# A change to a kernel

A Trainium2 kernel in raw Bass. Each change is traced through the code before it is run; then its result is given, and at the end why.

## The inputs

From the reference program:

~~~python
kernel_name = 'mk_decoder_postln_d4_seqx_r4_2b7e84'
~~~

The reference program's inputs, by name, type and shape:

~~~text
x: float32 [4, 512, 512]
ctx_512: float32 [4, 512, 128]
L0_attn_slope_rate: float32 [16, 1, 1]
L0_attn_W_qkvu: float32 [2048, 512]
L0_attn_W_out: float32 [512, 512]
L0_ffn_gate_w: float32 [512, 8]
L0_ffn_up_w: float32 [512, 2048]
L0_ffn_down_w: float32 [2048, 512]
L0_ffn_expert_weight: float32 [512, 512]
L0_ffn_ln_gamma: float32 [512]
L0_ffn_ln_beta: float32 [512]
L1_attn_qkv_w: float32 [16, 48]
L1_attn_conv_w0: float32 [8, 1, 3, 3]
L1_attn_conv_b0: float32 [8]
L1_attn_conv_w1: float32 [8, 1, 3, 3]
L1_attn_conv_b1: float32 [8]
L1_attn_proj_w: float32 [16, 16]
L1_attn_proj_b: float32 [16]
L1_attn_ln_w: float32 [16]
L1_attn_ln_b: float32 [16]
L1_xattn_Wq: float32 [128, 128]
L1_xattn_Wk: float32 [128, 128]
L1_xattn_gamma_raw: float32 []
L1_ffn_w_gate: float32 [2048, 512]
L1_ffn_w_up: float32 [2048, 512]
L1_ffn_w_down: float32 [512, 2048]
L2_attn_WQ_w: float32 [512, 512]
L2_attn_WQ_b: float32 [512]
L2_attn_WK_w: float32 [512, 512]
L2_attn_WK_b: float32 [512]
L2_attn_WV_w: float32 [512, 512]
L2_attn_WV_b: float32 [512]
L2_attn_WO_w: float32 [512, 512]
L2_attn_WO_b: float32 [512]
L2_xattn_Wq: float32 [512, 512]
L2_xattn_Wkv_expand: float32 [1024, 128]
L2_xattn_Wout: float32 [512, 512]
L2_ffn_gate_weight: float32 [64, 512]
L2_ffn_w_gate: float32 [64, 512, 192]
L2_ffn_w_up: float32 [64, 512, 192]
L2_ffn_w_down: float32 [64, 192, 512]
L3_attn_Wq: float32 [512, 512]
L3_attn_bq: float32 [512]
L3_attn_Wk: float32 [512, 512]
L3_attn_bk: float32 [512]
L3_attn_Wv: float32 [512, 512]
L3_attn_bv: float32 [512]
L3_attn_Wc: float32 [512, 512]
L3_attn_bc: float32 [512]
L3_xattn_W_k: float32 [128, 128]
L3_xattn_b_k: float32 [128]
L3_xattn_ln_gamma: float32 [512]
L3_xattn_ln_beta: float32 [512]
L3_ffn_w1: float32 [2048, 512]
L3_ffn_b1: float32 [2048]
L3_ffn_w2: float32 [512, 2048]
L3_ffn_b2: float32 [512]
~~~

## The kernel

This version passes the check below. Parts that the changes do not touch are left out, as marked.

~~~python
import numpy as np
import concourse.bass as bass
from concourse import mybir
F32 = mybir.dt.float32
BF16 = mybir.dt.bfloat16
F32R = mybir.dt.float32r
U32 = mybir.dt.uint32
I32 = mybir.dt.int32
ALU = mybir.AluOpType
ACT = mybir.ActivationFunctionType
AX = mybir.AxisListType
P = 128
NT = 16
# ... lines 14 to 17 left out
NE = 64
# ... lines 19 to 21 left out
class Engine:
# ... lines 23 to 28 left out
    def done(self, *key):
        self.n += 1
        for kk in ((), key):
            self.counted[self.name, self.stage, kk] = self.n
        return self.sems[self.stage], 1
# ... lines 34 to 38 left out
    def wait_ge(self, other, *key, stage=None):
        if key and type(key[-1]) is int and key[-1] < 0:
            return
        at = other.value(key, stage or other.stage)
        if at is None:
            assert not key or self.counted.get("first"), (self.name, other.name, key, stage)
            return
        sem, n = at
        if self.met.get(sem.name, 0) < n:
            self.met[sem.name] = n
            self.queue.wait_ge(sem, n)
# ... lines 50 to 55 left out
class Transfers:
# ... lines 57 to 59 left out
    def value(self, key, stage):
        at = self.counted.get(("dma", stage, key))
        return at and (self.sems[at[0]], at[1])
    def start(self, by, out, in_, *key, **kw):
        i, turn = self.n % len(self.sems), self.n // len(self.sems)
        self.n += 1
        if turn:
            if by.met.get(self.sems[i].name, 0) < 16 * turn:
                by.met[self.sems[i].name] = 16 * turn
                by.queue.wait_ge(self.sems[i], 16 * turn)
        by.queue.dma_start(out, in_, **kw).then_inc(self.sems[i], 16)
        self.counted["dma", self.stage, key] = i, 16 * turn + 16
class Banks:
    def __init__(self, k, aps):
        self.k, self.aps, self.n, self.by, self.at = k, aps, 0, [()] * len(aps), {}
    def take(self, *key, by):
        i = self.n % len(self.aps)
        self.n += 1
        for engine, *what in self.by[i]:
            self.k.pe.wait_ge(engine, *what)
        self.by[i], self.at[key] = by, i
        return self.aps[i]
    def of(self, *key):
        return self.aps[self.at[key]]
# ... lines 84 to 89 left out
def quad(ap):
    return ap.rearrange("p (k n) -> p k n", k=4)
def rows(ap):
    return ap.rearrange("(k p) n -> p k n", p=P)
class K:
    def __init__(self, nc, ins, out, counted):
        self.nc, self.ins, self.out = nc, ins, out
# ... lines 97 to 100 left out
        self.sp = Engine(nc, "sp", nc.sync, counted)
        self.dma = Transfers(nc, 24, counted)
        self.W = 51800
        self.arena_at = (nc.sbuf_base + 31) // 32 * 32
        self.arena = nc.alloc_sbuf_tensor("arena", [P, self.W], F32)
        self.ps = nc.alloc_psum_tensor("ps", [P, 8, 512], F32)
        self.off = 0
        self.nr = 0
        self.stages = []
    def alloc(self, shape, dt=F32):
        n = int(np.prod(shape))
        words = (n + 1) // 2 if dt == BF16 else n
        o = self.off = (self.off + 7) // 8 * 8
        self.off += words
        assert self.off <= self.W, f"sbuf {self.off}"
        return self.view(o, shape, dt)
# ... lines 117 to 122 left out
    def view(self, o, shape, dt=F32):
        n = int(np.prod(shape))
        a = self.arena[:, o:o + (n if dt != BF16 else n // 2)]
        return self.shaped(a.bitcast(dt) if dt != F32 else a, shape)
# ... lines 127 to 134 left out
    def bank(self, i, n=1):
# ... lines 136 to 153 left out
        self.dma.stage = label
        self.stages.append(label)
    def mm(self, out, lhsT, rhs, start, stop):
        return self.nc.tensor.matmul(out, lhsT, rhs, start=start, stop=stop, skip_group_check=True)
    def tr(self, out, in_):
        ident = self.idb if in_.dtype == BF16 else self.idf
        n = in_.shape[0]
        return self.nc.tensor.transpose(out, in_, ident[0:n, 0:n])
    def start(self):
        nc, dma, sp, dve, pool = self.nc, self.dma, self.sp, self.dve, self.pool
        self.X = self.alloc([NT, D])
        self.idf = self.alloc([P])
        self.idb = self.alloc([P], BF16)
        self.mq = self.alloc([P], BF16)
        self.mk = self.alloc([P], BF16)
        self.nhalf = self.alloc([32])
        self.st = self.alloc([4, 8])
        self.mv = self.alloc([4, 4])
        self.zb = [self.alloc([D]) for _ in range(4)]
        self.thr = self.alloc([NT])
        self.bsc = self.alloc([8])
        self.mex, self.mrow = self.alloc([2, 3]), self.alloc([2])
        self.base = self.off
        for e in (self.pe, self.act, dve, pool):
            e.begin("start")
        dma.stage = "start"
        self.stages.append("start")
        tmp = self.view(self.base, [3, P])
        dma.start(sp, self.idf, self.ins["c_ident"], "ident")
        dma.start(sp, tmp, self.ins["c_masks"], "masks")
        self.load_x(0)
        dve.wait_ge(dma, "masks")
        nc.vector.tensor_copy(self.idb, tmp[:, 0, :]).then_inc(*dve.done("idb"))
        nc.vector.tensor_copy(self.mq, tmp[:, 1, :]).then_inc(*dve.done("mq"))
        nc.vector.tensor_copy(self.mk, tmp[:, 2, :]).then_inc(*dve.done("mk"))
        nc.gpsimd.memset(self.nhalf, -0.5).then_inc(*pool.done("nhalf"))
# ... lines 190 to 197 left out
    def norm_rstd(self, i):
        nc, dve, pool, n = self.nc, self.dve, self.pool, i % 4
        pool.wait_ge(dve, "var", i)
        nc.gpsimd.tensor_scalar(self.mv[:, n, 2:3], self.mv[:, n, 1:2], 1e-5, 1.0, ALU.add, ALU.mult).then_inc(
            *pool.done("vareps", i))
        pool.wait_ge(pool, "vareps", i)
        nc.gpsimd.tensor_tensor(self.mv[:, n, 3:4], self.mv[:, n, 2:3], self.nhalf[:, 0:1], ALU.pow).then_inc(
            *pool.done("rstd", i))
# ... lines 206 to 210 left out
    def norm(self, i, last=NT - 1):
        self.norm_stats(i)
        if i:
            self.norm_x(i - 1)
        if i == last:
            self.norm_x(i)
# ... lines 217 to 231 left out
    pe, act, dve, dma = k.pe, k.act, k.dve, k.dma
# ... lines 233 to 280 left out
                nc.vector.tensor_copy(k.thr[:, n:n + 1], k.tm8[:, 0:1]).then_inc(*dve.done("thr", n))
            yield
def advance(part, steps):
    for _ in range(steps):
# ... lines 285 to 291 left out
    sp, dve, dma = k.sp, k.dve, k.dma
# ... lines 293 to 317 left out
    nc, dve, dma = k.nc, k.dve, k.dma
# ... lines 319 to 347 left out
def l0_attn(k):
    nc, ins, pe, act, dve, pool, sp, dma = k.nc, k.ins, k.pe, k.act, k.dve, k.pool, k.sp, k.dma
    k.stage("l0attn")
    k.off = k.base
    WQ, WO = k.alloc([4, 2048]), k.alloc([4, 512])
# ... lines 353 to 355 left out
    R, S4, OB = k.banks(0, 3), k.banks(3, 4), k.banks(7, 1)
# ... lines 357 to 368 left out
    LAGS = (0, 1, 2, 3, 4)
# ... lines 370 to 581 left out
def l0_xattn(k):
    nc, ins, pe, act, dve, pool, sp, dma = k.nc, k.ins, k.pe, k.act, k.dve, k.pool, k.sp, k.dma
    k.stage("l0xattn")
    k.off = k.base
# ... lines 586 to 604 left out
        for t4 in range(4):
# ... lines 606 to 649 left out
    def tensor():
        for what, i, j in order():
            b = i // 4
            if what == "prep2":
                bb = S1.take("kt", i, j, by=((act, "ks", i, j),))[:, 0, :].bitcast(BF16).rearrange("p (h n) -> p h n", n=P)
# ... lines 655 to 658 left out
            elif what == "qt":
                s1 = S1.take("qt", i, j, by=((act, "q", i, 2 * j + 1),))
                pe.wait_ge(pool, "qparts", i)
                for u in range(2):
                    bb = s1[:, u, :].bitcast(BF16).rearrange("p (h n) -> p h n", n=P)
# ... lines 664 to 674 left out
            elif what == "maxrows":
                bb = S1.take("mr", i, by=((dve, "mr", i),))[:, 0, 0:64].bitcast(BF16)
                pe.wait_ge(dve, "ms", i)
                k.tr(bb[0:96, :], ms).then_inc(*pe.done("mr", i))
            elif what == "second":
                v, t4 = tile(j)
                bb = S2.take("s2", i, j, by=((act, "p", i, j),))
# ... lines 682 to 696 left out
            elif what == "back":
                bb = quad(S1.take("ott", i, j, by=((dve, "oa", i, j),))[:, 0, :])
# ... lines 699 to 702 left out
    def scalar():
        for what, i, j in order():
            if what == "prep2":
# ... lines 706 to 708 left out
                bb = S1.of("kt", i, j)[:, 0, :].bitcast(BF16).rearrange("p (h n) -> p h n", n=P)
                act.wait_ge(pool, "kst0")
                nc.scalar.activation(KS[i % 2][:, :, j * P:j * P + P], bb, ACT.Copy).then_inc(*act.done("ks", i, j))
            elif what == "qt":
                s1 = S1.of("qt", i, j)
                for u in range(2):
# ... lines 715 to 717 left out
                    bb = s1[:, u, :].bitcast(BF16).rearrange("p (h n) -> p h n", n=P)
# ... lines 719 to 735 left out
        for what, i, j in order():
# ... lines 737 to 785 left out
        for what, i, j in order():
# ... lines 787 to 821 left out
def l0_ffn(k):
    nc, ins, pe, act, dve, pool, sp, dma = k.nc, k.ins, k.pe, k.act, k.dve, k.pool, k.sp, k.dma
    k.stage("l0ffn")
    k.off = k.base
# ... lines 826 to 836 left out
    YB, H, R = k.banks(0, 4).aps, k.banks(4, 2), k.banks(6, 2)
    k.ring = R
    def order():
        for t4 in range(4):
# ... lines 841 to 877 left out
        for what, n in order():
# ... lines 879 to 915 left out
    def scalar():
        for what, n in order():
# ... lines 918 to 932 left out
            elif what == "gate":
                act.wait_ge(pe, "e", n)
                act.wait_ge(dve, "scale", n)
                act.wait_ge(dve, "y", n - 4)
                nc.scalar.activation(ES[n % 4], R.of("e", n), ACT.Copy, scale=sm[:, n, 8:9]).then_inc(*act.done("e", n))
    def vector():
        for what, n in order():
            if what == "finish":
# ... lines 941 to 945 left out
                nc.vector.bn_stats(sm[:, n, 9:15], YS[n % 3]).then_inc(*dve.done("ybn", n))
                dve.wait_ge(dve, "ybn", n)
                nc.vector.bn_aggr(sm[:, n, 16:18], sm[:, n, 9:15]).then_inc(*dve.done("yvar", n))
# ... lines 949 to 952 left out
            elif what == "finish2":
# ... lines 954 to 956 left out
                nc.vector.scalar_tensor_tensor(out=k.zb[n % 4], in0=YS[n % 3], scalar=sm[:, n, 19:20], in1=XG[n % 4], op0=ALU.mult,
                                               op1=ALU.add).then_inc(*dve.done("z", n))
                k.norm(n)
            elif what == "ticks":
                advance(k.thr_parts[2], n)
            elif what == "gate":
# ... lines 963 to 965 left out
                nc.vector.tensor_tensor(sm[:, n, 8:9], sm[:, n, 0:1], sm[:, n, 1:2], ALU.add).then_inc(*dve.done("scale", n))
    def gpsimd():
        for what, n in order():
            if what == "finish":
# ... lines 970 to 973 left out
                nc.gpsimd.tensor_tensor(sm[:, n, 19:20], sm[:, n, 18:19], k.nhalf[:, 0:1], ALU.pow).then_inc(*pool.done("yrstd", n))
            elif what == "finish2":
                k.norm_rstd(n)
# ... lines 977 to 983 left out
    vector()
    gpsimd()
def l1_attn(k):
# ... lines 987 to 993 stand in the diff
    BD, BP, CW, LB, PM = k.l1_consts
    BV, BR, BL, ONE = k.alloc([3, 64]), k.alloc([64]), k.alloc([512]), k.alloc([P])
    mark = k.off
# ... lines 997 to 999 left out
    SG, AA = [k.alloc([8 - OWN, 8, 8]) for _ in range(2)], [k.alloc([8, 8, 8]) for _ in range(2)]
    A2 = [k.alloc([8, 16, 8]) for _ in range(2)]
    LE = [k.alloc([8, 8, 8]) for _ in range(3)]
# ... lines 1003 to 1012 stand in the diff
    QP = [k.bank(6 + j)[:, 0, 0:64 * OWN].rearrange("p (w i c) -> p w i c", w=OWN, i=8) for j in range(2)]
    BD1 = BD[:, 1, 192:256].rearrange("p (x c) -> p x c", c=8)
# ... lines 1015 to 1021 stand in the diff
            if n < NJ:
                yield "qk", n
            if n >= 2:
                yield "lepe", n - 2
            if 1 <= n <= NJ:
                yield "av", n - 1
            if n < NJ:
                yield "soft", n
            if n + 1 < NJ:
# ... lines 1031 to 1033 left out
            if 1 <= n <= NJ:
                yield "over", n - 1
    def group(sset, il):
        return 4 * (il % 4) + 2 * sset + il // 4
    def a2(n):
        return n if n < 8 else 8 + (n - 8) // 2
    def wait_a2(engine, n):
        c = a2(n) - 2
# ... lines 1042 to 1057 stand in the diff
        for i in range(NT):
            pe.wait_ge(dve, "x", i, stage="l0ffn")
            r = early.take("xt", i, by=((act, "xt", i),))
            for c in range(4):
# ... lines 1062 to 1066 left out
        for what, n in order():
            if what == "front" and n < 8:
                for t2 in range(2):
                    for c2 in range(2):
                        r = R.take("q", n, t2, c2, by=((act, "l", n, t2, c2),))
                        for c in range(2):
                            l = XT[:, 2 * c2 + c, (2 * n + t2) * P:(2 * n + t2) * P + P]
                            k.mm(r[:, 256 * c:256 * c + 256], l, BD[:, 0, :], True, False)
                            t = k.mm(r[:, 256 * c + 192:256 * c + 256], ONE[0:1], BR[0:1], False, True)
                        t.then_inc(*pe.done("q", n, t2, c2))
            elif what == "front":
                sset, c = (n - 8) // 4, (n - 8) % 4
                def col(il):
                    return XT[:, c, group(sset, il) * P:group(sset, il) * P + P]
                r = R.take("l", n, by=((act, "le", n),))
                k.mm(r, ONE[0:1], BL[0:1], True, False)
# ... lines 1083 to 1091 left out
            elif what == "back" and n < 8:
                pe.wait_ge(pool, "a2", n)
                for t2 in range(2):
                    r = R.take("bt", n, t2, by=((act, "yt", n, t2),))
                    for h in range(2):
                        c = 256 * t2 + 128 * h
                        t = k.tr(r[:, h * P:h * P + P], A2[a2(n) % 2].rearrange("p a b c -> p (a b c)")[:, c:c + 128])
                    t.then_inc(*pe.done("bt", n, t2))
            elif what == "back" and n % 2:
                pe.wait_ge(pool, "a2", n)
                for q4 in range(2):
                    r = R.take("bt", n, q4, by=((act, "yt", n, q4),))
                    for j in range(4):
                        t = k.tr(r[:, j * P:j * P + P], A2[a2(n) % 2][:, 4 * q4 + j].rearrange("p w c -> p (w c)"))
                    t.then_inc(*pe.done("bt", n, q4))
        pe.wait_ge(act, "yt", NJ - 1, 1)
        pe.wait_ge(dve, "attn", NJ - 1)
        pe.wait_ge(dve, "centred weights")
        for s, rl in skew(16, LAGS):
            if s == 0:
# ... lines 1112 to 1122 stand in the diff
    def scalar():
        for i in range(NT):
            act.wait_ge(pe, "xt", i)
            col = 256 * (i // 8) + 64 * (i // 4 % 2) + 16 * (i % 4)
# ... lines 1127 to 1131 left out
        for what, n in order():
            if what == "front":
# ... lines 1134 to 1136 left out
                act.wait_ge(pool, "a2", n - 3)
# ... lines 1138 to 1140 left out
                if n < 8:
                    for t2 in range(2):
                        for c2 in range(2):
                            act.wait_ge(pe, "q", n, t2, c2)
                            w = slice(4 * t2 + 2 * c2, 4 * t2 + 2 * c2 + 2)
# ... lines 1146 to 1169 left out
            elif what == "soft":
                act.wait_ge(dve, "centred", n)
                act.wait_ge(pool, "av", n - 2)
                nc.scalar.activation(SP[n % 2], SP[n % 2], ACT.Exp, scale=SCL).then_inc(*act.done("exp", n))
                act.wait_ge(act, "exp", n)
                nc.scalar.activation(SG[n % 2], SP[n % 2][:, OWN:8], ACT.Copy).then_inc(*act.done("e", n))
            elif what == "back" and n < 8:
                for t2 in range(2):
                    act.wait_ge(pe, "bt", n, t2)
                    nc.scalar.activation(YT1[:, :, (2 * n + t2) * P:(2 * n + t2) * P + P],
                                         R.of("bt", n, t2)[:, 0:256].rearrange("p (h n) -> p h n", h=2), ACT.Copy).then_inc(
                        *act.done("yt", n, t2))
            elif what == "back" and n % 2:
                sset, half = (n - 8) // 4, (n - 8) // 2 % 2
                for q4 in range(2):
                    gi = group(sset, 4 * q4) * P
                    act.wait_ge(pe, "bt", n, q4)
                    nc.scalar.activation(YT2[:, half, :].rearrange("p (l n) -> p l n", l=4)[:, :, gi:gi + P],
                                         quad(R.of("bt", n, q4)), ACT.Copy).then_inc(*act.done("yt", n, q4))
        for s, rl in skew(16, LAGS):
            if s == 0:
                act.wait_ge(pe, "r", rl)
                act.wait_ge(dve, "yss", rl - 4)
                nc.scalar.activation(Z[rl % 4], RB.of("r", rl)[:, 0, :], ACT.Square).then_inc(*act.done("ysq", rl))
# ... lines 1194 to 1197 left out
    def vector():
# ... lines 1199 to 1202 left out
        for br, b in enumerate((BR, BL)):
            b = b.rearrange("p (x c) -> p x c", c=8)
            nc.vector.tensor_copy(b, CW[:, br, 3].unsqueeze(1).to_broadcast(list(b.shape))).then_inc(*dve.done())
# ... lines 1206 to 1219 left out
        for w, name in ((BP.rearrange("p b (x c) -> p (b x) c", c=16), "weights"), (LB[:, 0, :].rearrange("p (x c) -> p x c", c=16), "bias")):
            mean = mz[0].rearrange("p a b -> p (a b)")[:, 0:32]
            dve.settle()
            nc.vector.tensor_reduce(mean, w, AX.X, ALU.add).then_inc(*dve.done())
            dve.settle()
            nc.vector.tensor_scalar(mean, mean, 1.0 / 16, None, ALU.mult).then_inc(*dve.done())
            dve.settle()
            nc.vector.tensor_tensor(w, w, mean.unsqueeze(2).to_broadcast([P, 32, 16]), ALU.subtract).then_inc(
                *dve.done("centred " + name))
        dve.also("centred weights")
        for what, n in order():
# ... lines 1231 to 1237 left out
            elif what == "soft":
# ... lines 1239 to 1242 left out
                dve.wait_ge(dve, "attn", n - 2)
# ... lines 1244 to 1255 left out
            elif what == "over":
# ... lines 1257 to 1264 left out
                dve.wait_ge(dve, "attn", n - 1)
                nc.vector.tensor_reduce(AP, PR[n % 2].rearrange("p (s c) -> p s c", c=8), AX.X, ALU.add).then_inc(*dve.done("asum", n))
                dve.wait_ge(dve, "asum", n)
                dve.wait_ge(pool, "a2", n - 2)
                nc.vector.tensor_tensor(AA[n % 2].rearrange("p w i c -> p (w i) c"), aa, r.unsqueeze(2).to_broadcast([P, 64, 8]), ALU.mult
                                        ).then_inc(*dve.done("attn", n))
        for e in (act, dve, pool, pe):
            dve.wait_ge(e, *{"act": ("yt", NJ - 1, 1), "dve": ("attn", NJ - 1), "pool": ("a2", NJ - 1), "pe": ("bt", NJ - 1, 1)}[e.name])
        for s, rl in skew(16, LAGS):
            y, z, m = Y[rl % 4], Z[rl % 4], sm[rl % 4]
# ... lines 1275 to 1281 left out
            elif s == 2:
# ... lines 1283 to 1293 left out
                dve.wait_ge(dve, "tn", rl - 4)
                nc.vector.tensor_tensor(y3, RB.of("r", rl)[:, 0, :].rearrange("p (x c) -> p x c", c=16),
                                        m[:, 3, :].unsqueeze(2).to_broadcast([P, 32, 16]), ALU.mult).then_inc(*dve.done("yn", rl))
            elif s == 3:
# ... lines 1298 to 1310 stand in the diff
        nc.gpsimd.memset(ONE, 1.0).then_inc(*pool.done("one"))
        for what, n in order():
            if what == "qk":
                pool.wait_ge(act, "l", n)
# ... lines 1315 to 1326 left out
            elif what == "lepe":
                pool.wait_ge(dve, "attn", n)
                wait_a2(pool, n)
                le, aa, o = LE[n % 3], AA[n % 2], A2[a2(n) % 2]
                if n < 8:
                    o = o.rearrange("p a b c -> p (a b c)")[:, 0:512].rearrange("p (w i c) -> p w i c", w=8, i=8)
                    nc.gpsimd.tensor_tensor(o, le, aa, ALU.add).then_inc(*pool.done("a2", n))
                else:
                    nc.gpsimd.tensor_tensor(o[:, :, 8 * (n % 2):8 * (n % 2) + 8, :], le.rearrange("p w i c -> p i w c"),
                                            aa.rearrange("p w i c -> p i w c"), ALU.add).then_inc(*pool.done("a2", n))
        for s, rl in skew(16, LAGS):
            y = Y[rl % 4]
            if s == 2:
                pool.wait_ge(dve, "yn", rl)
# ... lines 1341 to 1348 stand in the diff
    vector()
    gpsimd()
def bit_weights(k):
    k.WG, k.WU, k.WD = k.alloc([4, 2048], BF16), k.alloc([4, 2048], BF16), k.alloc([16, 512], BF16)
    k.HM = k.alloc([P])
    k.bitoff = k.off
def l1_xattn(k):
# ... lines 1356 to 1406 stand in the diff
                for j in range(2):
                    act.wait_ge(pe, "qk", i, j)
                    if i >= 2:
                        act.wait_ge(pe, "s", 4 * (i - 2) + 3)
                    nc.scalar.activation(QK[i % 2][j], R.of("qk", i, j), ACT.Copy, scale=SIM if j == 0 else 1.0).then_inc(
# ... lines 1412 to 1426 stand in the diff
        dve.settle()
        nc.vector.reciprocal(gr[:, 1:2], gr[:, 1:2]).then_inc(*dve.done())
        dve.settle()
        nc.vector.tensor_scalar(gr[:, 2:3], gr[:, 1:2], -1.0, 2.0, ALU.mult, ALU.add).then_inc(*dve.done("mixed"))
        nc.vector.tensor_scalar(gr[:, 3:4], gr[:, 1:2], 0.5, None, ALU.mult).then_inc(*dve.done("half"))
        for what, i in order():
            if what == "learned":
# ... lines 1434 to 1458 stand in the diff
    vector()
    gpsimd()
def moe_place(k):
# ... lines 1462 to 1464 left out
def l1_ffn(k):
    nc, ins, pe, act, dve, pool, sp, dma = k.nc, k.ins, k.pe, k.act, k.dve, k.pool, k.sp, k.dma
    k.stage("l1ffn")
    k.off = k.bitoff
    R = k.banks(0, 8)
# ... lines 1470 to 1474 left out
    HA, HB = ([k.alloc([2048]) for _ in range(2)] for _ in range(2))
# ... lines 1476 to 1482 left out
    early = k.W - 4104
    assert k.off <= early
    k.early2 = [k.view(early + 2048 * j, [4, 512]) for j in range(2)]
    sc = k.bsc
    HN = float(1.0 / np.sqrt(2048))
    LAG = dict(quant=0, turn=1, up=2, up2=2, hadamard=3, stats=4, scale=4, clip=4, down=5)
# ... lines 1489 to 1495 left out
    def butterfly(f, i, lv, op):
        src, dst = (HA, HB) if lv % 2 == 0 else (HB, HA)
# ... lines 1498 to 1500 left out
    def tensor():
        for what, i in order("hadamard down up turn"):
            if what == "turn":
                bb = eighths(R.take("xt", i, by=((act, "xt", i),)))
# ... lines 1505 to 1516 left out
            elif what == "hadamard":
                pe.wait_ge(dve, "u", i, 3)
                for c in range(4):
                    bb = quad(R.take("it", i, c, by=((act, "it", i, c),)))
# ... lines 1521 to 1529 left out
            elif what == "down":
                pe.wait_ge(act, "yb", i)
                for c in range(2):
                    bb = eighths(R.take("yt", i, c, by=((act, "yt", i, c),)))
                    for j in range(8):
                        t = k.tr(bb[:, j, :], YB[i % 2][:, (8 * c + j) * P:(8 * c + j + 1) * P])
                    t.then_inc(*pe.done("yt", i, c))
                r = R.take("y", i, by=((dve, "z", i),))
                for j in range(16):
                    pe.wait_ge(act, "yt", i, j // 8)
                    t = k.mm(r, YT[i % 2][:, j, :], k.WD[:, j, :], j == 0, j == 15)
                t.then_inc(*pe.done("y", i))
    def scalar():
        for what, i in order("hadamard scale down up clip up2 turn quant"):
# ... lines 1544 to 1548 left out
            elif what in ("up", "up2"):
                for c in (0, 1) if what == "up" else (2, 3):
# ... lines 1551 to 1554 left out
                    nc.scalar.activation(SG[n % 3], R.of("g", i, c), ACT.Silu, scale=sm[:, i, 2:3]).then_inc(*act.done("g", i, c))
# ... lines 1556 to 1586 left out
        for what, i in order("quant stats hadamard clip down up"):
# ... lines 1588 to 1645 left out
        for what, i in order("hadamard down"):
            if what == "hadamard":
                pool.wait_ge(dve, "b1", i)
                butterfly(nc.gpsimd.tensor_tensor, i, 2, ALU.add).then_inc(*pool.done("b2", i))
                butterfly(nc.gpsimd.tensor_tensor, i, 2, ALU.subtract).then_inc(*pool.done("b2", i))
# ... lines 1651 to 1677 left out
    sp, dve, dma = k.sp, k.dve, k.dma
# ... lines 1679 to 1700 left out
    nc, dve, dma = k.nc, k.dve, k.dma
# ... lines 1702 to 1730 left out
def route_place(k, spare, pairs, wide, big):
    at = [0] * len(spare)
# ... lines 1733 to 1753 left out
    pe, act, dve, dma = k.pe, k.act, k.dve, k.dma
# ... lines 1755 to 1797 left out
def route_dve(k, what, i, ring):
    nc, pe, act, dve, pool, dma = k.nc, k.pe, k.act, k.dve, k.pool, k.dma
    j = i % 2
    ee, mm, rw, sc, t8, s8 = k.rEE[j], k.rMM[j], k.rRW[j], k.rSC[j], k.rT8[j], k.rS8[j]
# ... lines 1802 to 1842 left out
        nc.vector.tensor_scalar(k.rIX[j].bitcast(U32), s8, -1.0, None, ALU.add).then_inc(*dve.done("at", i))
# ... lines 1844 to 1848 left out
    elif what == "table":
# ... lines 1850 to 1862 left out
        nc.vector.tensor_copy(PF[:, 2, :], ring.of("before")[:, 0:NE]).then_inc(*dve.done("before"))
        dve.wait_ge(dve, "before")
        for a in range(2):
            at, c = k.rIO[:, a:a + 1], 4 * NE * a
# ... lines 1867 to 1887 left out
        nc.vector.tensor_scalar(k.mrow.bitcast(U32), EX[:, 1, :, 3], 1024.0, None, ALU.min).then_inc(*dve.done("row"))
# ... lines 1889 to 1892 left out
    dve, pool, dma = k.dve, k.pool, k.dma
# ... lines 1894 to 1899 left out
def l2_attn(k):
    nc, ins, pe, act, dve, pool, sp, dma = k.nc, k.ins, k.pe, k.act, k.dve, k.pool, k.sp, k.dma
    k.stage("l2attn")
    k.off = k.base
    SC = float(32) ** -0.5
    WQ, WK = k.early2
    WV, WO = k.alloc([4, 512]), k.alloc([4, 512])
    BQ, BK, BV, BO = k.alloc([4]), k.alloc([4]), k.alloc([512]), k.alloc([512])
# ... lines 1908 to 1913 left out
    SEL, stg = k.alloc([4, P], BF16), k.alloc([4, P])
    mres, RZ, MX, ONE = k.alloc([16]), k.alloc([512]), k.alloc([2, 4, 4]), k.alloc([32])
# ... lines 1916 to 1918 left out
    CT = [WK[:, 1, :], WK[:, 2, :], WK[:, 3, :], WV[:, 1, :]]
    S, R, OB, ZB = k.banks(0, 2, 2), k.banks(4, 2), k.banks(6, 1), k.banks(7, 1)
# ... lines 1921 to 1936 left out
        for t4 in range(4):
            yield "xt", t4
        for what in ("q", "k"):
# ... lines 1940 to 1990 left out
        for what, n in order():
# ... lines 1992 to 2020 left out
    def tensor():
        part = ternary_pe(k, R)
        for what, n in order():
# ... lines 2024 to 2100 left out
            elif what == "pv":
                m, kt = divmod(u, 4)
                _, q0 = seen(kt)
                if kt == 0:
                    ob = OB.take("o", n // 4, by=((dve, "ot", n // 4),))
                    zb = ZB.take("z", n // 4, by=((dve, "rz", n // 4),))
# ... lines 2107 to 2132 left out
        for what, n in order():
# ... lines 2134 to 2168 left out
        for what, n in order():
# ... lines 2170 to 2221 left out
        for what, n in order():
# ... lines 2223 to 2240 left out
def l3_attn(k):
    nc, pe, act, dve, pool, dma = k.nc, k.pe, k.act, k.dve, k.pool, k.dma
    k.stage("l3attn", soft=True)
    k.off = k.base
    SC = float(32) ** -0.5
    WQ, WK, WV, WO = k.early
    BQ, BK, BV, BO = k.early_b
    second = [k.alloc([4, 512]) for _ in range(4)]
    assert k.off <= k.sums_end
    k.off = k.sums_end
# ... lines 2251 to 2254 left out
    SM = k.alloc([2, 5, 16])
    S, R = k.banks(0, 3, 2), k.banks(6, 2)
    heads = [slice(32 * g, 32 * g + 32) for g in range(4)]
    def order():
        for t4 in range(4):
# ... lines 2260 to 2279 left out
        for what, n in order():
# ... lines 2281 to 2327 left out
    def scalar():
        act.wait_ge(dma, "early_bq", stage="l2ffn")
        act.wait_ge(dma, "early_bk", stage="l2ffn")
        for what, n in order():
# ... lines 2332 to 2337 left out
            elif what in ("q", "k"):
# ... lines 2339 to 2341 left out
                nc.scalar.activation((QT if what == "q" else KT)[b % 2][:, m, :], R.of(what, n), ACT.Identity,
                                     bias=(BQ if what == "q" else BK)[:, m:m + 1]).then_inc(*act.done(what, n))
            elif what == "first":
# ... lines 2345 to 2347 left out
                for g in range(4):
# ... lines 2349 to 2351 left out
                    nc.scalar.activation(JK[g % 2][:, 0:keys], S.of("s", n, g // 2)[:, g % 2, 0:keys], ACT.Exp,
                                         bias=SM[:, i % 2, 0, h:h + 1], scale=SC, accum_out=SM[:, i % 2, 1, h:h + 1]).then_inc(
# ... lines 2354 to 2361 left out
        for what, n in order():
# ... lines 2363 to 2401 left out
        for what, n in order():
# ... lines 2403 to 2410 left out
def l2_ffn(k):
    nc, ins, pe, act, dve, pool, sp, dma = k.nc, k.ins, k.pe, k.act, k.dve, k.pool, k.sp, k.dma
    k.stage("l2ffn")
    k.off = k.base
# ... lines 2415 to 2417 left out
    ER, GB = k.alloc([768]), k.alloc([2, 2 * P])
# ... lines 2419 to 2432 left out
    R = k.banks(0, 8)
# ... lines 2434 to 2442 left out
        of = {}
# ... lines 2444 to 2504 left out
        for what, n in blocks():
# ... lines 2506 to 2539 left out
        for what, n in blocks():
# ... lines 2541 to 2552 left out
        for what, n in blocks():
# ... lines 2554 to 2594 left out
        for what, n in blocks():
# ... lines 2596 to 2615 left out
def l3_xattn(k):
    nc, ins, pe, act, dve, pool, sp, dma = k.nc, k.ins, k.pe, k.act, k.dve, k.pool, k.sp, k.dma
    k.stage("l3xattn")
    k.off = k.base
    k.tW1, k.tW2 = k.ralloc([4, 2048]), k.ralloc([16, 512])
    k.ternoff = k.off
    CT, WK, bk, GB = k.alloc([4, 512]), k.alloc([P]), k.alloc([1]), k.alloc([2, 512])
# ... lines 2623 to 2629 left out
    R = k.banks(0, 8)
    SC = float(512) ** -0.5
    LAGS = (0, 1, 2, 3)
# ... lines 2633 to 2731 left out
                nc.gpsimd.tensor_tensor(z, z, GB[:, 1, :], ALU.add).then_inc(*pool.done("zb", i))
# ... lines 2733 to 2739 left out
def l3_ffn(k):
    nc, ins, pe, act, dve, pool, sp, dma = k.nc, k.ins, k.pe, k.act, k.dve, k.pool, k.sp, k.dma
    k.stage("l3ffn")
    k.off = k.ternoff
# ... lines 2744 to 2749 left out
    YB, H, R = k.banks(0, 4).aps, k.banks(4, 2), k.banks(6, 2)
    def order():
        for t4 in range(4):
# ... lines 2753 to 2778 left out
        for what, n in order():
# ... lines 2780 to 2809 left out
    def scalar():
        act.wait_ge(dma, "b1")
        for what, n in order():
# ... lines 2813 to 2818 left out
            elif what == "up":
# ... lines 2820 to 2822 left out
                nc.scalar.activation(HF[n % 2], H.of("h", n), ACT.Gelu, bias=B1[:, m:m + 1]).then_inc(*act.done("hf", n))
                act.wait_ge(pe, "yd", n - 4, 3) if n >= 4 else None
                nc.scalar.activation(HH[n % 4], H.of("h", n), ACT.Gelu, bias=B1[:, m:m + 1]).then_inc(*act.done("hh", n))
    def vector():
        for what, n in order():
# ... lines 2828 to 2838 left out
            elif what == "finish":
# ... lines 2840 to 2842 left out
                nc.vector.tensor_tensor(k.zb[n % 4], YS[n % 3], YB[n % 4], ALU.add).then_inc(*dve.done("z", n))
                k.norm(n)
    def gpsimd():
        pool.wait_ge(dma, "b2")
        for what, n in order():
            if what == "finish":
                pool.wait_ge(dve, "z", n - 3)
                nc.gpsimd.tensor_tensor(YS[n % 3], k.X[:, n, :], B2, ALU.add).then_inc(*pool.done("xb", n))
                k.norm_rstd(n)
# ... lines 2852 to 2856 left out
def layout(a):
# ... lines 2858 to 2860 left out
    def rep(x, *shape):
        return np.ascontiguousarray(np.broadcast_to(np.asarray(x), shape))
    d = {}
    d["x"] = np.asarray(a["x"])
    d["ctx_512"] = np.asarray(a["ctx_512"])
# ... lines 2866 to 2871 stand in the diff
    s = np.asarray(a["L0_attn_slope_rate"]).reshape(16)
    d["slope_k"] = rep(s, P, 16)
    d["slope_q"] = np.ascontiguousarray(np.repeat(s.reshape(4, 4).T, 32, axis=0))
# ... lines 2875 to 2878 left out
def layout_rest(a, d, T, rep, f):
    for n in ("L0_ffn_up_w", "L0_ffn_down_w", "L0_ffn_expert_weight", "L0_ffn_gate_w", "L3_attn_Wq"):
        d[n] = np.asarray(a[n])
    d["L0_ffn_ln"] = rep(np.stack([np.asarray(a["L0_ffn_ln_gamma"]), np.asarray(a["L0_ffn_ln_beta"])]), P, 2, 512)
# ... lines 2883 to 2888 left out
    while len(h) < P:
        h = np.block([[h, h], [h, -h]]).astype(f)
# ... lines 2891 to 2897 left out
    for lab, names, tr in (("L2_attn", ("WQ", "WK", "WV", "WO"), True), ("L3_attn", ("q", "k", "v", "c"), False)):
        for n, o in zip(names, "qkvo"):
            w, b = (f"{lab}_{n}_w", f"{lab}_{n}_b") if tr else (f"{lab}_W{n}", f"{lab}_b{n}")
            d[f"{lab}_{o}"] = T(a[w]) if tr else np.asarray(a[w])
# ... lines 2902 to 2927 left out
    c0, c1 = np.asarray(a["L1_attn_conv_w0"])[:, 0], np.asarray(a["L1_attn_conv_w1"])[:, 0]
# ... lines 2929 to 2953 left out
        k.dma.stage = "out"
# ... lines 2955 to 2963 left out
        ins = {name[3:]: nc.dram_tensor(name, v.shape, mybir.dt.from_np(v.dtype), kind="ExternalInput").ap()
               for name, v in arrays.items()}
# ... lines 2966 to 2970 left out
~~~

## The check

Each version is built for the chip and then run in the instruction-level simulator with its race detector on. The run must end, and the outputs must be finite and agree with the reference within bounds. A version can fail by a data race, a semaphore race, a deadlock, NaN or inf, wrong values, a read of memory that it has not written, or a refusal by the build. The simulator fills memory that was never written with NaN and refuses most reads of bytes that still belong to an earlier tile.

## Change 1, to the kernel above

~~~diff
--- before.py
+++ after.py
@@ -987,7 +987,6 @@
     nc, ins, pe, act, dve, pool, sp, dma = k.nc, k.ins, k.pe, k.act, k.dve, k.pool, k.sp, k.dma
     k.stage("l1attn", soft=True)
     k.off = k.l1_off
-    xt_off = k.off
     OWN = 4
     XT = k.alloc([4, 2048])
     YT1, YT2 = k.alloc([2, 2048]), k.alloc([2, 2048])
@@ -1003,10 +1002,14 @@
     mz = [k.alloc([3, 64]) for _ in range(2)]
     assert k.off <= k.W
     k.off = mark
+    k.tn_off = (k.off + 7) // 8 * 8
     TN = k.alloc([16, 16, 32])
     Y, Z = ([k.alloc([512]) for _ in range(4)] for _ in range(2))
     sm = [k.alloc([4, 32]) for _ in range(4)]
-    OUT = k.view(xt_off, [NT, 512])
+    k.l1_next_off = k.off
+    k.TN, k.l1_next = TN, [k.alloc(shape) for shape in ([2, 32], [4, 512], [2, P], [4])]
+    k.l1_next_end = k.off
+    assert k.off <= k.W
     early, R, RB = k.banks(4, 2), k.banks(0, 3), k.banks(0, 4, 2)
     AP = k.bank(3)[:, 0, :]
     SP = [k.bank(4 + j)[:, 0, :].rearrange("p (w i j) -> p w i j", w=8, i=8) for j in range(2)]
@@ -1015,7 +1018,7 @@
     XV = XT.rearrange("p k (l r) -> p (k l) r", l=4)
     SCL = float(8) ** -0.5
     NJ = 16
-    LAGS = (0, 1, 2, 3)
+    LAGS = (0, 1, 2, 4)
     def order():
         yield "front", 0
         for n in range(NJ + 2):
@@ -1042,16 +1045,10 @@
         if c >= 0:
             engine.wait_ge(pe, "bt", c if c < 8 else 2 * c - 7, 1)
     def loads():
-        for rl in range(16):
-            sp.wait_ge(dve, "tn", rl)
-        sp.wait_ge(pe, "r", 15)
-        for p8 in (0, 2, 1, 3, 4, 6, 5, 7):
-            sset, lh, b2 = p8 // 4, p8 // 2 % 2, p8 % 2
-            bb = 2 * sset + b2
-            for c4 in range(4):
-                src = TN[16 * p8:16 * p8 + 16].rearrange("p (t c) r x -> p c t (r x)", c=4)[:, c4]
-                p0 = 32 * c4 + lh
-                dma.start(sp, OUT[p0:p0 + 31:2, 4 * bb:4 * bb + 4, :], src, "out", bb, lh, c4)
+        for e in (act, dve, pool, pe):
+            sp.wait_ge(e, *{"act": ("yt", NJ - 1, 1), "dve": ("attn", NJ - 1), "pool": ("a2", NJ - 1), "pe": ("bt", NJ - 1, 1)}[e.name])
+        for a, n in zip(k.l1_next, ("c_windows", "ctx_T", "L1_xattn_W", "L1_gamma")):
+            dma.start(sp, a[:, 0:1] if n == "L1_gamma" else a, ins[n], n)
     def tensor():
         pe.wait_ge(dma, "c_perm", stage="l0ffn")
         pe.wait_ge(act, stage="l0ffn")
@@ -1112,11 +1109,11 @@
                 r = RB.take("r", rl, by=((dve, "tn", rl),))
                 c0 = 512 * (rl // 4) + rl % 4
                 c1 = c0 + 509
+                k.mm(r[:, 0, :], ONE[0:1], LB[0:1, 0, :], True, False)
                 for h in range(2):
                     o = r[:, 0, 256 * h:256 * h + 256]
-                    k.mm(o, YT1[:, h, c0:c1:4], BP[:, 0, :], True, False)
-                    k.mm(o, YT2[:, h, c0:c1:4], BP[:, 1, :], False, False)
-                    k.mm(o, ONE[0:1], LB[0:1, 0, 256 * h:256 * h + 256], False, True)
+                    k.mm(o, YT1[:, h, c0:c1:4], BP[:, 0, :], False, False)
+                    k.mm(o, YT2[:, h, c0:c1:4], BP[:, 1, :], False, h == 1)
                 for c in range(4):
                     t = k.tr(r[:, 1, c * P:c * P + P], XT[:, c, c0:c1:4])
                 t.then_inc(*pe.done("r", rl))
@@ -1298,13 +1295,6 @@
                 dve.wait_ge(pool, "yb", rl)
                 nc.vector.tensor_tensor(TN[:, :, rl, :].rearrange("p c x -> p x c"), RB.of("r", rl)[:, 1, :].rearrange(
                     "p (x c) -> p x c", c=16), y3, ALU.add).then_inc(*dve.done("tn", rl))
-        for i in range(NT):
-            for lh in range(2):
-                for c4 in range(4):
-                    dve.wait_ge(dma, "out", i // 4, lh, c4)
-            dve.wait_ge(dve, "x", i - 4)
-            nc.vector.tensor_tensor(k.zb[i % 4], k.X[:, i, :], OUT[:, i, :], ALU.add).then_inc(*dve.done("z", i))
-            k.norm(i)
     def gpsimd():
         pool.wait_ge(pe, stage="l0ffn")
         pool.wait_ge(dve, stage="l0ffn")
@@ -1341,8 +1331,6 @@
                 nc.gpsimd.tensor_tensor(y, y, LB[:, 1, :], ALU.mult).then_inc(*pool.done("yg", rl))
                 pool.wait_ge(pool, "yg", rl)
                 nc.gpsimd.tensor_tensor(y, y, LB[:, 2, :], ALU.add).then_inc(*pool.done("yb", rl))
-        for i in range(NT):
-            k.norm_rstd(i)
     loads()
     tensor()
     scalar()
@@ -1356,51 +1344,69 @@
     nc, ins, pe, act, dve, pool, sp, dma = k.nc, k.ins, k.pe, k.act, k.dve, k.pool, k.sp, k.dma
     k.stage("l1xattn")
     k.off = k.base
+    TN, (SEL, CT, W, gr) = k.TN, k.l1_next
     R = k.banks(0, 8)
     bit_weights(k)
-    CT, W, gr = k.alloc([4, 512]), k.alloc([2, P]), k.alloc([4])
+    AL = [k.alloc([4, 512]) for _ in range(2)]
+    assert k.off <= k.tn_off
+    k.off = k.tn_off + 8192
     QK = [[k.alloc([512]) for _ in range(2)] for _ in range(2)]
-    SS = [k.alloc([512]) for _ in range(3)]
-    WK = [k.alloc([512]) for _ in range(2)]
-    AL = [k.alloc([4, 512]) for _ in range(2)]
-    BB, XS = ([k.alloc([512]) for _ in range(2)] for _ in range(2))
+    WK, XS = ([k.alloc([512]) for _ in range(2)] for _ in range(2))
+    assert k.off <= k.l1_next_off
+    k.off = k.l1_next_end
+    Z = [k.zb, [k.alloc([512]) for _ in range(4)]]
+    ST, MV = k.alloc([2, 4, 8]), k.alloc([2, 4, 8])
     def order():
-        for b in range(5):
-            if b < 4:
-                yield "sims", b
-                for t4 in range(4):
-                    yield "learned", 4 * b + t4
-            if b:
-                for t4 in range(4):
-                    yield "mix", 4 * b - 4 + t4
+        for t in range(NT + 6):
+            if 5 <= t < NT + 5:
+                yield "mix", t - 5
+            if t < NT:
+                if t % 4 == 0:
+                    yield "sims", t // 4
+                yield "learned", t
+                yield "move", t
+            if 1 <= t <= NT:
+                yield "x1", t - 1
+            if t >= 6:
+                yield "x2", t - 6
     def loads():
-        dma.start(sp, CT, ins["ctx_T"], "ct")
-        dma.start(sp, W, ins["L1_xattn_W"], "w")
-        dma.start(sp, gr[:, 0:1], ins["L1_gamma"], "gamma")
         dma.start(sp, k.HM, ins["c_hadamard"], "hm")
         for n, w in enumerate((k.WG, k.WU, k.WD)):
             dma.start(sp, w.rearrange("p a b -> p (a b)"), k.bD[n], "bits", n)
     def tensor():
         for what, i in order():
             if what == "sims":
-                pe.wait_ge(dma, "ct")
-                pe.wait_ge(dma, "w")
                 for j in range(2):
                     r = R.take("qk", i, j, by=((act, "qk", i, j),))
                     k.mm(r, W[:, j, :], CT[:, i, :], True, True).then_inc(*pe.done("qk", i, j))
             elif what == "learned":
-                r = R.take("s", i, by=((act, "s", i),))
+                r = R.take("s", i, by=((dve, "al", i),))
                 q, kt = QK[i // 4 % 2]
                 pe.wait_ge(act, "qk", i // 4, 1)
                 k.mm(r, q[:, i % 4 * P:i % 4 * P + P], kt, True, True).then_inc(*pe.done("s", i))
+            elif what == "move":
+                half, b2, t4 = i // 8, i // 4 % 2, i % 4
+                r = R.take("m", i, by=((dve, "z1", i),))
+                for lh in range(2):
+                    src = slice(64 * half + 32 * lh, 64 * half + 32 * lh + 32)
+                    for c4 in range(4):
+                        t = k.mm(r[32 * c4:32 * c4 + 32], SEL[src, b2, :], TN[src, 4 * t4 + c4].rearrange("p r x -> p (r x)"),
+                                 lh == 0, lh == 1)
+                t.then_inc(*pe.done("m", i))
             elif what == "mix":
-                r = R.take("at", i, by=((dve, "sym", i),))
+                r = R.take("at", i, by=((dve, "z2", i),))
+                al, c = AL[i // 4 % 2], slice(i % 4 * P, i % 4 * P + P)
                 pe.wait_ge(dve, "al", i // 4 * 4 + 3)
+                k.mm(r, k.idf, al[:, i % 4, :], True, False)
                 for m in range(4):
-                    t = k.tr(quad(r)[:, m, :], AL[i // 4 % 2][:, m, i % 4 * P:i % 4 * P + P])
+                    t = k.mm(r[:, m * P:m * P + P], al[:, m, c], k.idf, False, m == 3)
                 t.then_inc(*pe.done("at", i))
+    def apply(u, i):
+        n = i % 4
+        act.wait_ge(pool, f"root{u}", i)
+        nc.scalar.activation(k.X[:, i, :], Z[u][n], ACT.Identity, bias=MV[:, u, n, 4:5], scale=MV[:, u, n, 3:4]).then_inc(
+            *act.done(f"x{u}", i))
     def scalar():
-        act.wait_ge(dma, "gamma")
         nc.scalar.activation(gr[:, 1:2], gr[:, 0:1], ACT.Exp, scale=-1.0).then_inc(*act.done("gamma"))
         for what, i in order():
             if what == "sims":
@@ -1412,15 +1418,24 @@
                         *act.done("qk", i, j))
             elif what == "learned":
                 act.wait_ge(pe, "s", i)
-                act.wait_ge(dve, "al", i - 3)
-                nc.scalar.activation(SS[i % 3], R.of("s", i), ACT.Copy).then_inc(*act.done("s", i))
-                act.wait_ge(act, "s", i)
                 act.wait_ge(dve, "al", i - 2)
-                nc.scalar.activation(WK[i % 2], SS[i % 3], ACT.Sigmoid).then_inc(*act.done("sig", i))
+                nc.scalar.activation(WK[i % 2], R.of("s", i), ACT.Sigmoid).then_inc(*act.done("sig", i))
+            elif what == "x1":
+                apply(1, i)
             elif what == "mix":
-                act.wait_ge(dve, "z", i - 2)
+                act.wait_ge(dve, "z2", i - 2)
                 act.wait_ge(dve, "mixed")
+                act.wait_ge(act, "x1", i)
                 nc.scalar.activation(XS[i % 2], k.X[:, i, :], ACT.Copy, scale=gr[:, 2:3]).then_inc(*act.done("xs", i))
+            elif what == "x2":
+                apply(0, i)
+    def stats(u, i):
+        n = i % 4
+        dve.wait_ge(dve, f"z{2 - u}", i)
+        dve.wait_ge(pool, f"root{u}", i - 4)
+        nc.vector.bn_stats(ST[:, u, n, 0:6], Z[u][n]).then_inc(*dve.done(f"bn{u}", i))
+        dve.wait_ge(dve, f"bn{u}", i)
+        nc.vector.bn_aggr(MV[:, u, n, 0:2], ST[:, u, n, 0:6]).then_inc(*dve.done(f"var{u}", i))
     def vector():
         dve.wait_ge(act, "gamma")
         nc.vector.tensor_scalar(gr[:, 1:2], gr[:, 1:2], 1.0, None, ALU.add).then_inc(*dve.done())
@@ -1434,25 +1449,38 @@
                 dve.wait_ge(act, "sig", i)
                 if i >= 8:
                     dve.wait_ge(pe, "at", i // 4 * 4 - 5)
-                    dve.wait_ge(dve, "sym", i // 4 * 4 - 5)
-                nc.vector.scalar_tensor_tensor(out=AL[i // 4 % 2][:, i % 4, :], in0=SS[i % 3], scalar=k.thr[:, i:i + 1], in1=WK[i % 2],
-                                               op0=ALU.is_ge, op1=ALU.mult).then_inc(*dve.done("al", i))
+                nc.vector.scalar_tensor_tensor(out=AL[i // 4 % 2][:, i % 4, :], in0=R.of("s", i), scalar=k.thr[:, i:i + 1],
+                                               in1=WK[i % 2], op0=ALU.is_ge, op1=ALU.mult).then_inc(*dve.done("al", i))
+            elif what == "move":
+                dve.wait_ge(pe, "m", i)
+                dve.wait_ge(act, "x1", i - 4)
+                nc.vector.tensor_tensor(Z[1][i % 4], R.of("m", i), k.X[:, i, :], ALU.add).then_inc(*dve.done("z1", i))
+                stats(1, i)
             elif what == "mix":
                 dve.wait_ge(pe, "at", i)
-                dve.wait_ge(dve, "al", i // 4 * 4 + 3)
-                dve.wait_ge(dve, "z", i - 2)
-                nc.vector.tensor_tensor(BB[i % 2], AL[i // 4 % 2][:, i % 4, :], R.of("at", i), ALU.add).then_inc(*dve.done("sym", i))
-                dve.wait_ge(dve, "sym", i)
                 dve.wait_ge(act, "xs", i)
-                dve.wait_ge(dve, "x", i - 4)
+                dve.wait_ge(act, "x0", i - 4)
                 dve.wait_ge(dve, "half")
-                nc.vector.scalar_tensor_tensor(out=k.zb[i % 4], in0=BB[i % 2], scalar=gr[:, 3:4], in1=XS[i % 2], op0=ALU.mult,
-                                               op1=ALU.add).then_inc(*dve.done("z", i))
-                k.norm(i)
+                nc.vector.scalar_tensor_tensor(out=Z[0][i % 4], in0=R.of("at", i), scalar=gr[:, 3:4], in1=XS[i % 2], op0=ALU.mult,
+                                               op1=ALU.add).then_inc(*dve.done("z2", i))
+                stats(0, i)
+    def root(u, i):
+        n = i % 4
+        m = MV[:, u, n, :]
+        pool.wait_ge(dve, f"var{u}", i)
+        pool.wait_ge(act, f"x{u}", i - 4)
+        nc.gpsimd.tensor_scalar(m[:, 2:3], m[:, 1:2], 1e-5, 1.0, ALU.add, ALU.mult).then_inc(*pool.done(f"vareps{u}", i))
+        nc.gpsimd.tensor_scalar(m[:, 5:6], m[:, 0:1], -1.0, 1.0, ALU.mult, ALU.mult).then_inc(*pool.done(f"mean{u}", i))
+        pool.wait_ge(pool, f"vareps{u}", i)
+        nc.gpsimd.tensor_tensor(m[:, 3:4], m[:, 2:3], k.nhalf[:, 0:1], ALU.pow).then_inc(*pool.done(f"rstd{u}", i))
+        pool.wait_ge(pool, f"rstd{u}", i)
+        nc.gpsimd.tensor_tensor(m[:, 4:5], m[:, 5:6], m[:, 3:4], ALU.mult).then_inc(*pool.done(f"root{u}", i))
     def gpsimd():
         for what, i in order():
-            if what == "mix":
-                k.norm_rstd(i)
+            if what == "move":
+                root(1, i)
+            elif what == "mix":
+                root(0, i)
     loads()
     tensor()
     scalar()
@@ -2866,6 +2894,7 @@
     ident = np.eye(P, dtype=f)
     i, j = np.arange(P)[None, :], np.arange(P)[:, None]
     d["c_ident"] = ident
+    d["c_windows"] = np.stack([(j % 32 // 16 == b) & (2 * (j % 16) + j % 64 // 32 == i) for b in range(2)], 1)[:, :, 0:32].astype(f)
     d["c_masks"] = np.stack([ident, np.where(i > j, f(NEG), f(0)), np.where(j > i, f(NEG), f(0))], 1).astype(f)
     d["c_iota"] = np.stack([i + 1 + 0 * j, np.where(i >= j, i - j, 1e30), 127 - j + 0 * i], 1).astype(f)
     d["c_block"] = (i // 32 == j // 32).astype(f)
~~~

### Trace

1. The hunks in order.
- l1_attn: `xt_off` and `OUT` go; `k.tn_off`, `k.l1_next` (SEL, CT, W, gr) are allocated after `sm`.
- `LAGS` last entry 3 becomes 4.
- `loads()`: the TN to OUT DMAs go; four loads into `l1_next` come, after waits on act, dve, pool, pe.
- Projection: the bias matmul moves first with start, over all of `r[:, 0, :]`; the rest accumulate.
- The final residual and norm loops on dve and pool go.
- l1_xattn: AL, QK, WK, XS are placed around TN; new `Z`, `ST`, `MV`; new `order()` with move, x1, x2.
- Waits on "ct", "w", "gamma" go.
- pe: "move" matmuls on 32-row slices; "mix" becomes matmuls against `idf`.
- act `apply`, dve `stats`, pool `root` replace `k.norm`.
- `c_windows` is added to the layout.

2. Projection bank. `k.mm(r[:, 0, :], ONE[0:1], LB[0:1, 0, :], True, False)` writes 128 partitions by 512 columns, one bank, clearing and then setting every bit. The four start=False matmuls add onto it. The transposes with their own start go to `r[:, 1, ...]`, the second bank, so the sum is intact.

3. `LAGS = (0, 1, 2, 4)` with four RB pairs. `RB.take("r", rl)` waits on dve "tn" of rl-4, and "tn" rl-4 now falls in the same tick as s=0 of rl. Tick 4: r 4 needs "tn" 0. The dve's work behind "r" 4 starts at s=1 of rl 4, in tick 5, after "tn" 0. `skew` is left out; no finding from the printed lines.

4. Loads into `l1_next`. These bytes start at `mark` + TN + Y, Z + sm and alias first-phase buffers. The sp waits on "yt" 15, "attn" 15, "a2" 15 and "bt" 15, the same list the dve uses before writing the second-phase buffers. That covers the overwrite. The readers in l1_xattn lose `pe.wait_ge(dma, "ct")`, `"w"` and `act.wait_ge(dma, "gamma")`. No printed line waits on these four DMAs, nor on TN's last write "tn" 15 before "move" 0. Both rest on `k.stage("l1xattn")`, called without `soft`, whose body is left out.

5. Placement. TN is 16·16·32 = 8192 words, matching `k.tn_off + 8192`. QK is 4·512 and WK, XS 4·512, in all 4096 words, exactly Y and Z (8·512), and `sm` adds 512 before `l1_next_off`, so that assert holds. `bit_weights` takes 3·4096 + 128 = 12416 words and AL 4096, so `tn_off` must be at least base + 16512. `mark` is `l1_off` + 4096·... with XT 8192, YT1 and YT2 8192, plus 896 for BV, BR, BL, ONE = 17280 above `l1_off`, which suffices if `l1_off` is not below base; its line is left out. The tail total cannot be formed.

6. "move", i=0: half 0, b2 0, t4 0. lh=0 uses `src` 0:32, lh=1 uses 32:64, both into `r[32*c4:32*c4+32]`. Each c4 is its own quadrant, so the four start=True matmuls do not clear each other. Values: source j = 32·lh + 16·b2 + m maps to column 2m + lh, as the old `OUT[p0:p0+31:2]` did with p8 = 4·half + 2·lh + b2; index `4*t4 + c4` matches `(t c)`. For i=15 `src` is 64:96 and 96:128, consistent. The concern: lh=0 and lh=1 are different row tiles writing one bank and quadrant with no wait between. The Trainium skill, "PSUM — Partial Sum Buffer", states that two TensorE writes from different row tiles of one tiling mode into one bank and quadrant collide. No line separates the c4=3, lh=0 matmul from the lh=1 group. This is a possible bank conflict, at the first move.

7. "mix". `k.mm(r, k.idf, al[:, i % 4, :], True, False)` copies the row block; `al[:, m, c]` as lhsT against `idf` adds its transpose in columns 128m. That reproduces the old `BB`. The overwrite of AL at learned 8 waits for "at" 3, issued at t=8; in tick 8 mix 3 comes before learned 8 on both queues, and pe needs only "al" 3. No cycle.

8. Bank ring of 8. Takes: t0 qk, qk, s0, m0; t1 s1, m1; t2 s2, m2; t3 s3 on bank 0, waiting "qk" 0,0. Bank "s" is released by dve "al", which waits act "sig" i, so the act read and dve read of that bank are in sequence. At t5, "at" 0 is take 14, bank 6, waiting "al" 2. All releases lie in earlier ticks.

9. X and Z. dve "z1" i reads X[i]; act "x1" i overwrites it behind root1 ← var1 ← bn1 ← z1. "xs" waits "x1" i; "x0" i follows root0 ← z2 ← "xs" i. Z[1] reuse waits "x1" i-4, Z[0] reuse "x0" i-4, which is at tick i+2, earlier than mix i at i+5. MV columns 3:5 are rewritten behind `pool.wait_ge(act, f"x{u}", i - 4)`. ST and MV 0:2 reuse waits "root" i-4. These close.

10. `root`, u=1, i=0, on pool. Instruction 1 writes `m[:, 2:3]` and increments to count n ("vareps"). Instruction 2 writes `m[:, 5:6]` and increments to n+1 ("mean"). `pool.wait_ge(pool, "vareps")` waits for n. Instruction 3 writes `m[:, 3:4]`, count n+2 ("rstd"). `pool.wait_ge(pool, "rstd")` waits for n+2, then instruction 4 reads `m[:, 5:6]` and `m[:, 3:4]`. Is "mean" covered? All share one semaphore per engine and stage, and n+2 requires all three increments, instruction 2's included, since instruction 4 is not yet issued. So the read of column 5 is ordered. Could the wait for n be met by instruction 2 alone? The Trainium skill, "GPSIMD Engine Reference", has each core working through its instructions in order and completion needing all eight, so 1 completes before 2. Closed.

11. The dve prologue: "mixed" and "half" both read `gr[:, 1:2]` after a settle, unchanged. Operands: `scalar_tensor_tensor` has one PSUM input; pool touches only SBUF; act bias and scale are fp32 pointers. Later stages that named dve "x" of l1xattn would lose it; those lines are left out, and l1ffn starts with an unsoft stage.

12. Weighing. Values and semaphore chains close on the printed lines. Two accesses stay open: the loads and TN read across the stage boundary with their explicit waits removed (step 4), and the unseparated row-tile writes into one bank and quadrant (step 6). The second follows from printed lines on every move, and is met at move 0. Both would show as a data race, which is the forecast.

Verdict before the run: it fails with a data race (chance of passing: 42 in 100).

### Result

The version failed with a data race.

~~~text
PsumBankConflict: PSUM bank conflict (core 0): PE WRITE(ps) and the earlier PE WRITE(ps) both use PSUM bank 3, partitions 0-31, and nothing orders them: the earlier instruction is PE instruction #5239 and engine PE is only synchronized with PE instructions through #5237. PSUM collision: two Tensor Engine matmuls from different row tiles (stationary operands at SBUF partitions 0 and 32, tiling mode 32x32) write the same PSUM bank quadrant (partitions 0-31 and 0-31) without ordering. The PE array runs different row tiles of one tiling mode concurrently; on trn2 this is NRT error 1004 (PSUM_COLLISION) at 4 or more fp32 columns per matmul and silently wrong sums at 1-2 columns.
Prior Instruction I-15347 :  PE Matmult out=[dt.float32@ps_set+1536:[[4096, 32], [1, 512]]] in=[dt.float32@arena_set+30712:[[51800, 32], [1, 512]], dt.float32@arena_set+43512:[[51800, 32], [1, 32]]] start_tensor_calc=True stop_tensor_calc=False tile_size=(32, 32) tile_position=(0, 0) 
Current Instruction I-15351 :  PE Matmult out=[dt.float32@ps_set+1536:[[4096, 32], [1, 512]]] in=[dt.float32@arena_set+1688312:[[51800, 32], [1, 512]], dt.float32@arena_set+1701112:[[51800, 32], [1, 32]]] start_tensor_calc=False stop_tensor_calc=True tile_size=(32, 32) tile_position=(32, 0) 
~~~

## Trying a fix

Step 6 found this: #5239 is move 0's lh=0, c4=0 matmul (SBUF partition 0), I-15347; I-15351 is lh=1, c4=0 (partition 32). Both write bank 3, partitions 0-31. One 64-row contraction per c4 sums both windows and leaves one row tile.

~~~diff
--- before.py
+++ after.py
@@ -1388,9 +1388,8 @@
                 half, b2, t4 = i // 8, i // 4 % 2, i % 4
                 r = R.take("m", i, by=((dve, "z1", i),))
-                for lh in range(2):
-                    src = slice(64 * half + 32 * lh, 64 * half + 32 * lh + 32)
-                    for c4 in range(4):
-                        t = k.mm(r[32 * c4:32 * c4 + 32], SEL[src, b2, :], TN[src, 4 * t4 + c4].rearrange("p r x -> p (r x)"),
-                                 lh == 0, lh == 1)
+                src = slice(64 * half, 64 * half + 64)
+                for c4 in range(4):
+                    t = k.mm(r[32 * c4:32 * c4 + 32], SEL[src, b2, :], TN[src, 4 * t4 + c4].rearrange("p r x -> p (r x)"),
+                             True, True)
                 t.then_inc(*pe.done("m", i))
             elif what == "mix":
~~~

Each quadrant of the move bank now gets one matmul per move, so no second row tile meets it within a move. `c_windows` already maps all 64 rows, with column 2*(j%16) + j%64//32, so the sum is unchanged. The four outputs stay in separate quadrants. New risk: the build must accept 64 rows by 32 columns at row 0 or 64. Faults after move 0 may have been hidden, but the traced chains close, which favours a pass. Chance of passing: 80 in 100.

The patched version passed the check.

The simulator accepts the 64-row by 32-column matmuls; the move values hold, and no further fault shows. The patched version was not run on a chip. The patch cures the fault: each quadrant of a move bank has one writer per move, with no wait added. The move by TensorE that the change set out to make stays whole.

## Why change 1 failed

The rule is in the message and in the Trainium skill, "PSUM — Partial Sum Buffer": software must order the writes that different row tiles of one tiling mode make to one bank and quadrant. One accumulation group does not order them. On a chip with 512 columns an overlap would raise error 1004; not run on a chip. Before the change the windows moved by DMA from `TN` to `OUT`, so no such matmuls existed.

The trace in hindsight. Step 6 decided it, with the bank given by the take order in step 8. It rated the conflict only "possible", yet no line orders the pair on any schedule. It pointed at the c4=3 boundary; the reported pair shares c4=0. Two clauses are false. Step 1 has `k.tn_off` allocated after `sm`; it is set before `TN`, and only `k.l1_next` comes after `sm`. Step 7 says pe needs only "al" 3 for "at" 3, but its `R.take` is take 23, bank 7, and also waits for "al" 5. That release lies in tick 5, so the finding of no cycle stands.

Steps 3, 4, 5 and 11 rested on left-out lines: `skew`, the body of `k.stage`, `l1_off` and later waits on "x". The patched version differs only in "move", so the other open access of step 12 (the dropped "ct", "w" and "gamma" waits, and the TN read) stands there too and drew no report in the simulator.

To carry over. When matmuls take operands from partition slices narrower than 128 rows, list each one's operand start partition and output bank and quadrant. Two of one tiling mode with different starts and the same bank and quadrant need a semaphore wait or an explicit drain between them, or a single matmul over the joined rows, even when they form one accumulation group.
